# A change to a kernel

A Trainium2 kernel in raw Bass. Each change is traced through the code before it is run; then its result is given, and at the end why.

## The inputs

From the reference program:

~~~python
kernel_name = 'mk_early_fusion_d1_tok_img768_r4_32d4cd'
~~~

The reference program's inputs, by name, type and shape:

~~~text
x: float32 [8, 3, 64, 64]
txt: float32 [8, 128, 192]
L0_tok_W0: float32 [64, 48]
L0_tok_b0: float32 [64]
L0_tok_W1: float32 [64, 192]
L0_tok_b1: float32 [64]
L0_tok_W2: float32 [64, 768]
L0_tok_b2: float32 [64]
L0_tok_Wf: float32 [192, 192]
L0_tok_bf: float32 [192]
L0_tok_idx0: int32 [4096]
L0_tok_idx1: int32 [1024]
L0_tok_idx2: int32 [256]
L0_attn_w_qkv: float32 [12, 3, 192, 64]
L0_attn_w_o: float32 [768, 192]
L0_ffn_Wr: float32 [8, 192]
L0_ffn_Wi: float32 [8, 768, 192]
L0_ffn_bi: float32 [8, 768]
L0_ffn_Wo: float32 [8, 192, 768]
L0_ffn_bo: float32 [8, 192]
~~~

## The kernel

This version passes the check below. Parts that the changes do not touch are left out, as marked.

~~~python
from contextlib import ExitStack
import numpy as np
import concourse.bass as bass
from concourse import mybir
F32 = mybir.dt.float32
F32R = mybir.dt.float32r
I32 = mybir.dt.int32
U32 = mybir.dt.uint32
ALU = mybir.AluOpType
ACT = mybir.ActivationFunctionType
AX_X = mybir.AxisListType.X
P = 128
B = 8
IMG, CH, GP = 64, 3, 16
TOK_IMG = IMG * IMG // GP
TOK_TXT = 128
SEQ = TOK_IMG + TOK_TXT
D = 192
KH = D // 2
MT = SEQ // P
NT = B * MT
NTOK = NT * P
HEADS, DH = 12, 64
NPAIR = HEADS // 2
DI = HEADS * DH
EMB = 64
E = 8
# ... lines 28 to 63 stand in the diff
    def sem(name):
        return ctx.enter_context(nc.semaphore(name))
# ... lines 66 to 72 stand in the diff
        wr = sb(ctx, "wr", [KH, 2, E])
        epsc = sb(ctx, "epsc", [P, 1])
# ... lines 75 to 80 stand in the diff
        i2 = sb(tk, "i2", [P, GP], I32)
        i2b = sb(tk, "i2b", [P, GP], I32)
# ... lines 83 to 105 left out
        at = ExitStack()
# ... lines 107 to 113 left out
        pr = [sb(at, f"pr{i}", [P, MT, SEQ]) for i in range(2)]
        pT = sb(at, "pT", [P, MT, SEQ])
        nmax = sb(at, "nmax", [P, 2, MT])
# ... lines 117 to 154 stand in the diff
        yv = [sb(mo, f"yv{u}", [P, D]) for u in range(2)]
        zc = [[sb(mo, f"z{c}{u}", [P, MT, D]) for u in range(2)] for c in range(2)]
        mo.close()
        bank = [ctx.enter_context(nc.psum_tensor(f"bank{i}", [P, 512], F32)) for i in range(8)]
        s_idx, s_const, s_g, s_i2, s_tokw, s_txt, s_moew = map(sem, (
            "indices_loaded", "constants_loaded", "patches_gathered", "level2_index_ready",
            "tokenizer_weights_loaded", "text_loaded", "expert_weights_loaded"))
        s_attw, s_xginit = sem("attention_weights_loaded"), sem("slots_initialised")
# ... lines 163 to 165 left out
        ln_chain, ln_var, ln_std, ln_rstd = sem("ln_dve_step"), sem("variances_ready"), sem("std_ready"), sem("rstd_ready")
        a_xn = sem("batch_normalised")
        x_full = [sem("projection0_ready"), sem("projection1_ready")]
        x_hi = [sem("projection0_high_part_ready"), sem("projection1_high_part_ready")]
        w_split, w_high = sem("attention_weights_split"), sem("attention_weights_high_parts")
        x_free = [sem("projection0_copied"), sem("projection1_copied")]
        s_full, s_max, exp_done = sem("scores_ready"), sem("max_ready"), [sem(f"exp_done{m}") for m in range(MT)]
        r_ready, p_ready, p_free = sem("sum_inverted"), sem("probs_ready"), [sem("probs0_used"), sem("probs1_used")]
# ... lines 174 to 186 stand in the diff
            "hidden_transpose_copied", "expert_out_ready", "expert_bias_added", "expert_out_weighted"))
        b_addr, b_dst = sem("next_addresses_copied"), sem("addresses_ready")
        y_free = [sem("result0_free"), sem("result1_free")]
# ... lines 190 to 196 stand in the diff
            if kt == 0:
                return oT[0:KH, 2 * part:2 * part + 2, :].rearrange("p a b -> p (a b)")
            return v[0:KH, part, :]
        @block.sync
        def _(sp):
# ... lines 202 to 215 left out
            sp.dma_start(bf_bc[:], bf.broadcast_to([P, D])).then_inc(s_tokw, 16)
            for b in range(B):
# ... lines 218 to 244 stand in the diff
            sp.wait_ge(b_x, NBLK + 2)
            for b in range(B):
# ... lines 247 to 249 left out
                for c in range(2):
                    src = z[c * NTOK + b * SEQ:c * NTOK + (b + 1) * SEQ, :].rearrange("(m p) d -> p m d", p=P)
# ... lines 252 to 259 left out
        def _(pool):
# ... lines 261 to 274 left out
            for i in range(GP):
                pool.indirect_dma_start(out=g2[:, i, :], out_offset=None, in_=xp2,
                                        in_offset=bass.IndirectOffsetOnAxis(ap=i2[:, i:i + 1], axis=0)).then_inc(s_g, 16)
            pool.wait_ge(t_h, 16)
            for i in range(2):
# ... lines 280 to 296 stand in the diff
                    pool.nop(nofuse=True)
                    pool.indirect_dma_start(out=z, out_offset=bass.IndirectOffsetOnAxis(ap=dst[u][:, 0:1].bitcast(I32), axis=0),
                                            in_=yv[u][:], in_offset=None).then_inc(b_scat[u], 16)
# ... lines 300 to 302 left out
        def _(pe):
# ... lines 304 to 371 left out
            PB = [bank[0], bank[1]]
# ... lines 373 to 375 left out
            pe.wait_ge(s_attw, 16 * 7)
# ... lines 377 to 383 stand in the diff
                    last = pe.matmul(o, lhsT(kt, a), rhs(kt, c), start=i == 0, stop=i == len(steps_) - 1)
# ... lines 385 to 407 left out
            def transpose_probs(b, n, j):
                e = n * MT + j
                pe.wait_ge(t_free[e % 2], b * (HEADS * MT // 2) + e // 2 + PRIMED)
# ... lines 411 to 417 stand in the diff
                    transpose_tokens(b, b + 1)
                elif n == 9:
                    fills.settled(b)
                    project(b, 0, 0)
# ... lines 422 to 427 stand in the diff
                for j in range(2):
# ... lines 429 to 432 left out
            project(0, 1, 1)
# ... lines 434 to 451 stand in the diff
                    for j in range(MT):
                        e = n * MT + j
                        pe.wait_ge(t_free[e % 2], b * (HEADS * MT // 2) + e // 2 + 1 + PRIMED)
# ... lines 455 to 464 left out
                for m in range(MT):
                    o = PB[fills.next(m % 2, b)]
                    for p in range(NPAIR):
# ... lines 468 to 492 stand in the diff
                pe.wait_ge(b_xev, n + PRIMED)
# ... lines 494 to 496 left out
            def hidden(n, u, expert):
                pe.wait_ge(b_xev, n + 1 + PRIMED)
                for f in range(2):
                    cols = bass.ds(expert * F + f * FH, FH)
                    pe.matmul(HB[f][:, 0:FH], xT[u][0:KH, 0, :], wi[0:KH, 0, cols], start=True, stop=False)
# ... lines 502 to 507 stand in the diff
            block_transpose(0, 0)
# ... lines 509 to 530 left out
        def _(act):
# ... lines 532 to 564 left out
            act.activation(rstd[:], mv[:, :, 1], ACT.Sqrt, bias=epsc[:]).then_inc(ln_std, 1)
            for kt in range(2):
                for part in range(3):
# ... lines 568 to 574 stand in the diff
            def tokens(b):
# ... lines 576 to 584 left out
            def projected(b, p, j):
                full(j, b)
                if j == 0:
                    act.activation(qT[p % 2][0][:], bank[0][:, 0:SEQ], ACT.Copy, scale=DH ** -0.5).then_inc(x_hi[0], 1)
# ... lines 589 to 595 stand in the diff
                    tokens(b)
                elif n == 9:
                    projected(b, 0, 0)
# ... lines 599 to 604 stand in the diff
                               accum_out=rsum[:, n % 2, m:m + 1]).then_inc(exp_done[m], 1)
# ... lines 606 to 612 left out
            projected(0, 1, 0)
# ... lines 614 to 621 stand in the diff
                        e = n * MT + j
                        act.wait_ge(t_full, b * HEADS * MT + e + 1)
# ... lines 624 to 648 stand in the diff
            with act.Fori(0, NBLK // 2) as i:
# ... lines 650 to 654 left out
        def _(dve):
# ... lines 656 to 670 left out
            def layer_stats(done):
                for t in range(NT + MT):
                    last = dve.bn_stats(stats[:, t, :], h[:, t, :])
                last.then_inc(ln_chain, 1)
                dve.wait_ge(ln_chain, done)
                for t in range(NT + MT):
                    last = dve.bn_aggr(mv[:, t, :], stats[:, t, :])
                last.then_inc(ln_var, 1)
                dve.wait_ge(ln_var, done)
# ... lines 680 to 683 left out
            dve.wait_ge(ln_rstd, 1)
            for kt in range(2):
                for part in range(3):
# ... lines 687 to 694 stand in the diff
                seen.n[j] += 1
            def full(j, b):
                dve.wait_ge(x_full[j], seen.done(j, b) + 1)
                seen.n[j] += 1
# ... lines 699 to 714 left out
            def projected(b, p, j):
                high(j, b)
                if j == 0:
                    dve.scalar_tensor_tensor(out=qT[p % 2][1][:], in0=bank[0][:, 0:SEQ], scalar=DH ** -0.5, in1=qT[p % 2][0][:].bitcast(F32),
                                             op0=ALU.mult, op1=ALU.subtract).then_inc(x_free[0], 1)
                else:
# ... lines 721 to 727 stand in the diff
                    tokens(b)
                elif n == 9:
                    projected(b, 0, 0)
# ... lines 731 to 736 stand in the diff
            def pair_copied(b, p):
                dve.wait_ge(o_full, b * NPAIR + p + 1)
                dve.tensor_copy(oT[:, p, :], bank[7][:, 0:SEQ]).then_inc(o_free, 1)
# ... lines 740 to 756 left out
# ... lines 757 to 765 stand in the diff
                        row_max(b, n + 1, m)
# ... lines 767 to 780 stand in the diff
                for m in range(MT):
                    full(m % 2, b)
                    t = b * MT + m
# ... lines 784 to 862 stand in the diff
                dve.tensor_copy(xT[u][0:KH, :, :], bank[6][0:KH, 0:2 * P].rearrange("p (k n) -> p k n", k=2)).then_inc(b_xev, 1)
            def address_copy(u, it):
                dve.wait_ge(b_load[u], 16 * (it + 1))
# ... lines 866 to 902 left out
def shape_constants():
    a1 = interpolation(64, TOK_IMG)
    a2 = interpolation(16, TOK_IMG)
    big = np.zeros((P, B, TOK_IMG), np.float32)
    for b in range(B):
# ... lines 908 to 925 stand in the diff
# ... lines 926 to 955 left out
    given, aps = {}, {}
    for name, value in arrays.items():
# ... lines 958 to 965 stand in the diff
    return result.results[0]["out_0"]
~~~

## The check

Each version is built for the chip and then run in the instruction-level simulator with its race detector on. The run must end, and the outputs must be finite and agree with the reference within bounds. A version can fail by a data race, a semaphore race, a deadlock, NaN or inf, wrong values, a read of memory that it has not written, or a refusal by the build. The simulator fills memory that was never written with NaN and refuses most reads of bytes that still belong to an earlier tile.

## Change 1, to the kernel above

~~~diff
--- before.py
+++ after.py
@@ -28,36 +28,43 @@
 F = 768
 FT = F // P
 FH = F // 2
+REGION = NTOK + P
 NBLK = 2 * NT + E
 NBLK_LOADED = NBLK + 4
+SPARE = NBLK_LOADED - 2 * NT
+SLOTS = E * REGION + SPARE * P
 ROW = D + 2
 EPS = 1e-5
 PRIMED = 1
 class FillCount:
-    def __init__(self, engine, free, ahead, per_batch):
-        self.engine, self.free, self.n = engine, free, [0, 0]
-        self.ahead, self.per_batch, self.in_loop = ahead, per_batch, False
+    def __init__(self, engine, free=None):
+        self.engine, self.free = engine, free
+        self.n, self.step_start, self.before, self.batch_first = [0, 0], [0, 0], None, None
     def enter_loop(self):
-        assert self.n == list(self.ahead)
-        self.in_loop, self.n = True, [0, 0]
+        self.before, self.n = self.n, [0, 0]
     def leave_loop(self):
-        assert self.n == list(self.per_batch)
+        self.n = [self.before[j] + (B - 1) * self.n[j] for j in range(2)]
+        self.before = None
+    def count(self, j, b, n, per_batch):
+        return n if self.before is None else (b - 1) * per_batch[j] + self.before[j] + n
     def done(self, j, b):
-        if not self.in_loop:
-            return self.n[j]
-        return b * self.per_batch[j] + self.ahead[j] + self.n[j]
+        return self.count(j, b, self.n[j], self.per_batch)
     def next(self, j, b):
         self.engine.wait_ge(self.free[j], self.done(j, b) + PRIMED)
         self.n[j] += 1
         return j
-    def settled(self, b, but=(0, 0)):
+    def settled(self, b):
         for j in range(2):
-            self.engine.wait_ge(self.free[j], self.done(j, b) - but[j] + PRIMED)
-FILLS = ((6, 6), (12, 11))
-SPLIT_FILLS = ((3, 3), (7, 7))
+            self.engine.wait_ge(self.free[j], self.done(j, b) + PRIMED)
+    def settled_before_step(self, b):
+        for j in range(2):
+            self.engine.wait_ge(self.free[j], self.count(j, b, self.step_start[j], self.per_batch) + PRIMED)
+    per_batch = (14, 13)
+class SplitCount(FillCount):
+    per_batch = (7, 7)
 def fused_layer_kernel(nc, xp0, xp1, xp2, txt, W0T, b0, W1T, b1, W2T, b2, WfT, bf, idx0, idx1, idx2,
                        wqkv, wo, WrT, WiT, bi, WoT, bo, base2, ident_c, tri_c, A1, A2, expert_of, keep,
-                       block_no, dest_c, xg_init, xg, z, out):
+                       region_c, place_c, block_no, dest_c, pad_rows, spare_rows, xg, z, out):
     ctx = ExitStack()
     def sb(stack, name, shape, dt=F32):
         return stack.enter_context(nc.sbuf_tensor(name, shape, dt))
@@ -66,7 +73,6 @@
     with ctx:
         h = sb(ctx, "h", [P, NT + MT, D])
         wi = sb(ctx, "wi", [KH + 1, 2, E * F])
-        wo2 = sb(ctx, "wo2", [P, E * FT, D])
         ident = sb(ctx, "ident", [P, P])
         tri = sb(ctx, "tri", [P, P])
         ones = sb(ctx, "ones", [P, P])
@@ -75,6 +81,14 @@
         stats = sb(ctx, "stats", [P, NT + MT, 6])
         mv = sb(ctx, "mv", [P, NT + MT, 2])
         rstd = sb(ctx, "rstd", [P, NT + MT])
+        dest = sb(ctx, "dest", [P, 2, NT], I32)
+        eo = sb(ctx, "eo", [P, E, MT])
+        kp = sb(ctx, "kp", [P, E * MT])
+        place = sb(ctx, "place", [P, 1])
+        nxt = sb(ctx, "nxt", [P, E])
+        bn = sb(ctx, "bn", [1, NBLK_LOADED, E])
+        bex = sb(ctx, "bex", [1, NBLK_LOADED], I32)
+        brow = sb(ctx, "brow", [1, NBLK_LOADED], I32)
         tk = ExitStack()
         i0 = sb(tk, "i0", [P, 2, GP], I32)
         i1 = sb(tk, "i1", [64, GP], I32)
@@ -117,38 +131,39 @@
         rsum = sb(at, "rsum", [P, 2, MT])
         rinv = sb(at, "rinv", [P, 2, MT])
         oT = sb(at, "oT", [P, NPAIR, SEQ])
+        rows = [sb(at, f"rows{c}", [P, MT, ROW]) for c in range(2)]
+        xt = sb(at, "xt", [KH, 2, SEQ])
+        mv2 = sb(at, "mv2", [P, MT, 2])
+        rs = sb(at, "rs", [P, 4, MT])
+        rsi = sb(at, "rsi", [P, MT], I32)
+        logits = sb(at, "logits", [P, MT, E])
+        mx8 = sb(at, "mx8", [P, MT, 8])
+        ix8 = sb(at, "ix8", [P, MT, 8], U32)
+        ixf = sb(at, "ixf", [P, 2, MT])
+        m01 = sb(at, "m01", [P, 2, E, MT])
+        msum = sb(at, "msum", [P, E * MT])
+        rank = sb(at, "rank", [P, 2, E * MT])
+        inc = sb(at, "inc", [P, E * MT])
+        slotf = sb(at, "slotf", [P, 2, MT])
+        sloti = sb(at, "sloti", [P, 2, MT], I32)
+        wts = sb(at, "wts", [P, 2, MT])
+        tmp = sb(at, "tmp", [P, 2, E * MT])
+        base = sb(at, "base", [P, E])
+        nbi = sb(at, "nbi", [P, E], I32)
+        nbf = sb(at, "nbf", [P, E])
+        binc = sb(at, "binc", [P, E])
+        padf = sb(at, "padf", [P, E])
+        padi = sb(at, "padi", [P, E], I32)
+        pads = sb(at, "pads", [P, E, ROW])
+        bcmp = sb(at, "bcmp", [1, NBLK_LOADED, E])
+        bexf = sb(at, "bexf", [1, NBLK_LOADED])
         at.close()
         mo = ExitStack()
+        wo2 = sb(mo, "wo2", [P, E * FT, D])
         bo_bc = sb(mo, "bo_bc", [P, E * D])
-        xn = [sb(mo, f"xn{c}", [P, NT, ROW]) for c in range(2)]
-        st = sb(mo, "st", [P, 4, D])
-        xt = sb(mo, "xt", [KH, 2, 4 * P])
-        logits = sb(mo, "logits", [P, NT, E])
-        mx8 = sb(mo, "mx8", [P, NT, 8])
-        ix8 = sb(mo, "ix8", [P, NT, 8], U32)
-        ixf = sb(mo, "ixf", [P, 2, NT])
-        eo = sb(mo, "eo", [P, E, NT])
-        kp = sb(mo, "kp", [P, E * NT])
-        bn = sb(mo, "bn", [1, NBLK_LOADED, E])
-        m01 = sb(mo, "m01", [P, 2, E, NT])
-        msum = sb(mo, "msum", [P, E * NT])
-        tot = sb(mo, "tot", [P, E * NT])
-        inc = sb(mo, "inc", [P, E * NT])
-        nbi = sb(mo, "nbi", [P, E], I32)
-        nbf = sb(mo, "nbf", [P, E])
-        binc = sb(mo, "binc", [P, E])
-        base = sb(mo, "base", [P, E])
-        slotf = sb(mo, "slotf", [P, 2, NT])
-        sloti = sb(mo, "sloti", [P, 2, NT], I32)
-        wts = sb(mo, "wts", [P, 2, NT])
-        tmp = sb(mo, "tmp", [P, E * NT])
-        bcmp = sb(mo, "bcmp", [1, NBLK_LOADED, E])
-        bexf = sb(mo, "bexf", [1, NBLK_LOADED])
-        bex = sb(mo, "bex", [1, NBLK_LOADED], I32)
         xr = [sb(mo, f"xr{u}", [P, ROW]) for u in range(2)]
         dst = [sb(mo, f"dst{u}", [P, 2]) for u in range(2)]
         dst_next = [sb(mo, f"dst_next{u}", [P, 2]) for u in range(2)]
-        dest = sb(mo, "dest", [P, 2, NT], I32)
         xT = [sb(mo, f"xT{u}", [KH + 1, 2, P]) for u in range(2)]
         hs = sb(mo, "hs", [P, F])
         hT = sb(mo, "hT", [P, FT, P])
@@ -174,13 +189,12 @@
         t_full, t_free = sem("probs_transposed"), [sem("transpose0_copied"), sem("transpose1_copied")]
         o_full, o_free = sem("head_pair_ready"), sem("head_pair_copied")
         h_done = sem("attention_added")
-        r_ln, r_copy, r_T, r_Tev, r_log, r_logev = map(sem, (
-            "router_input_ready", "routed_rows_copied", "router_input_transposed", "router_transpose_copied",
-            "logits_ready", "logits_copied"))
-        r_chain, r_d, r_e, r_m, r_cnt, r_slot, r_blk = map(sem, (
-            "router_dve_step", "logit_gap_ready", "gap_exp_ready", "choice_masks_ready", "ranks_ready", "slots_ready",
-            "block_experts_ready"))
-        s_scat = sem("rows_scattered")
+        r_ln, r_copy, r_gap, r_exp, r_masks, r_slot, r_free, r_end, r_blk = map(sem, (
+            "router_input_ready", "routed_rows_copied", "logit_gap_ready", "gap_exp_ready", "choice_masks_ready",
+            "slots_ready", "routed_rows_free", "pad_slots_ready", "block_experts_ready"))
+        r_chain = sem("router_dve_step")
+        s_scat, s_pads = sem("rows_scattered"), sem("padding_scattered")
+        s_rconst, s_rpad = sem("router_constants_loaded"), sem("padding_rows_loaded")
         b_load = [sem("block_loaded0"), sem("block_loaded1")]
         b_x, b_xev, b_h, b_g, b_t, b_tev, b_y, b_yev, b_yw = map(sem, (
             "block_transposed", "block_transpose_copied", "hidden_ready", "gelu_done", "hidden_transposed",
@@ -190,7 +204,7 @@
         b_scat = [sem("result_scattered0"), sem("result_scattered1")]
         z_load = [sem("results_loaded0"), sem("results_loaded1")]
         z_chain, z_sum, z_out = sem("first_result_added"), sem("output_tile_ready"), sem("output_stored")
-        primed = [*x_free, *exp_done, *p_free, *t_free, o_free, r_T, r_Tev, r_logev, r_copy, b_xev, b_tev, b_yev, *y_free]
+        primed = [*x_free, *exp_done, *p_free, *t_free, o_free, r_free, b_xev, b_tev, b_yev, *y_free]
         block = ctx.enter_context(nc.Block())
         h_flat = h[:].rearrange("p t d -> p (t d)")
         def staged(kt, part):
@@ -218,27 +232,32 @@
                 sp.dma_start(h[:, b * MT + 2, :], txt[b]).then_inc(s_txt, 16)
             sp.dma_start(wi[0:KH, :, :], WiT).then_inc(s_moew, 16)
             sp.dma_start(wi[KH:KH + 1, 1, :], bi).then_inc(s_moew, 16)
-            sp.dma_start(wo2[:], WoT).then_inc(s_moew, 16)
-            sp.dma_start(xg, xg_init).then_inc(s_xginit, 16)
+            for dst_, src in ((eo, expert_of), (kp, keep), (nxt, region_c), (place, place_c), (bn, block_no), (dest, dest_c)):
+                sp.dma_start(dst_[:], src).then_inc(s_rconst, 16)
+            sp.dma_start(xg[E * REGION:SLOTS, :], spare_rows).then_inc(s_xginit, 16)
             sp.wait_ge(t_h, 16)
             for kt in range(2):
                 for part in range(3):
                     sp.dma_start(staged(kt, part), wqkv[:, kt, part * DI:(part + 1) * DI]).then_inc(s_attw, 16)
             sp.dma_start(wot[:], wo).then_inc(s_attw, 16)
+            sp.dma_start(pads[:], pad_rows).then_inc(s_rpad, 16)
             sp.wait_ge(h_done, B * MT)
+            sp.dma_start(wo2[:], WoT).then_inc(s_moew, 16)
             sp.dma_start(bo_bc[:], bo.broadcast_to([P, E * D])).then_inc(s_moew, 16)
-            sp.dma_start(eo[:], expert_of).then_inc(s_attw, 16)
-            sp.dma_start(kp[:], keep).then_inc(s_attw, 16)
-            sp.dma_start(bn[:], block_no).then_inc(s_attw, 16)
-            sp.dma_start(dest[:], dest_c).then_inc(s_attw, 16)
+            sp.wait_ge(s_xginit, 16)
             sp.wait_ge(s_scat, 16 * 2 * NT)
+            sp.wait_ge(s_pads, 16 * E)
+            sp.wait_ge(r_blk, 1)
+            def first_slot(n):
+                return sp.value_load(brow[0:1, bass.ds(n, 1)], min_val=0, max_val=SLOTS - P)
             for u in range(2):
-                sp.dma_start(xr[u][:], xg[u * P:(u + 1) * P, :]).then_inc(b_load[u], 16)
+                sp.dma_start(xr[u][:], xg[bass.ds(first_slot(u), P), :]).then_inc(b_load[u], 16)
             with sp.Fori(0, NBLK // 2) as i:
                 for u in range(2):
+                    slot = first_slot(2 * i + 2 + u)
                     sp.wait_ge(b_x, 2 * i + u + 1)
                     sp.wait_ge(b_addr, 2 * i + u + 1)
-                    sp.dma_start(xr[u][:], xg[bass.ds((2 * i + 2 + u) * P, P), :]).then_inc(b_load[u], 16)
+                    sp.dma_start(xr[u][:], xg[bass.ds(slot, P), :]).then_inc(b_load[u], 16)
             for u in range(2):
                 sp.wait_ge(b_scat[u], 16 * (NBLK // 2))
                 sp.wait_ge(b_load[u], 16 * (NBLK // 2 + 1))
@@ -280,17 +299,27 @@
                 for s in range(2):
                     pool.memset(kz[i][0][s][DH:P, :].bitcast(F32), 0.0).then_inc(s_setup, 1)
                     pool.memset(kz[i][1][s][0:DH, :].bitcast(F32), 0.0).then_inc(s_setup, 1)
+            def scatter_rows(r):
+                pool.wait_ge(r_copy, r + 1)
+                pool.wait_ge(r_slot, r + 1)
+                pool.nop(nofuse=True)
+                for c in range(2):
+                    for m in range(MT):
+                        pool.indirect_dma_start(out=xg, out_offset=bass.IndirectOffsetOnAxis(ap=sloti[:, c, m:m + 1], axis=0),
+                                                in_=rows[c][:, m, :], in_offset=None).then_inc(s_scat, 16)
+                pool.wait_ge(s_scat, 16 * 2 * MT * (r + 1) if isinstance(r, int) else r * (16 * 2 * MT) + 16 * 2 * MT)
+                pool.sem_inc(r_free, 1)
+            with pool.Fori(1, B) as b:
+                scatter_rows(b - 1)
+            scatter_rows(B - 1)
+            pool.wait_ge(s_rpad, 16)
+            pool.wait_ge(r_end, 1)
+            for e in range(E):
+                pool.indirect_dma_start(out=xg, out_offset=bass.IndirectOffsetOnAxis(ap=padi[:, e:e + 1], axis=0),
+                                        in_=pads[:, e, :], in_offset=None).then_inc(s_pads, 16)
             pool.wait_ge(h_done, B * MT)
             for u in range(2):
                 pool.memset(xT[u][KH:KH + 1, 1, :], 1.0).then_inc(s_setup, 1)
-            pool.wait_ge(s_xginit, 16)
-            pool.wait_ge(r_slot, 1)
-            pool.wait_ge(r_ln, 6)
-            pool.wait_ge(r_copy, 6 + PRIMED)
-            for c in range(2):
-                for t in range(NT):
-                    pool.indirect_dma_start(out=xg, out_offset=bass.IndirectOffsetOnAxis(ap=sloti[:, c, t:t + 1], axis=0),
-                                            in_=xn[c][:, t, :], in_offset=None).then_inc(s_scat, 16)
             with pool.Fori(0, NBLK // 2) as i:
                 for u in range(2):
                     pool.wait_ge(b_yw, 2 * i + u + 1)
@@ -377,7 +406,7 @@
             pe.wait_ge(w_split, 6)
             pe.wait_ge(s_setup, 11)
             PARTS = ((0, 0), (0, 1), (1, 0))
-            fills = FillCount(pe, x_free, *FILLS)
+            fills = FillCount(pe, x_free)
             def split_product(o, lhsT, rhs, kts):
                 steps_ = [(kt, a, c) for kt in range(kts) for a, c in PARTS]
                 for i, (kt, a, c) in enumerate(steps_):
@@ -411,7 +440,29 @@
                 for m in range(MT):
                     last = pe.transpose(TB[e % 2][:, m * P:(m + 1) * P], pr[n % 2][:, m, j * P:(j + 1) * P], ident[:])
                 last.then_inc(t_full, 1)
-            def fill(b, n):
+            def route_transpose(b, r, kt):
+                pe.wait_ge(r_ln, r + 1)
+                o = PB[fills.next(kt, b)]
+                for m in range(MT):
+                    last = pe.transpose(o[0:KH, m * P:(m + 1) * P], rows[0][:, m, kt * KH:(kt + 1) * KH], ident[:])
+                last.then_inc(x_full[kt], 1)
+            def route_logits(b):
+                o = PB[fills.next(1, b)]
+                for m in range(MT):
+                    for kt in range(2):
+                        last = pe.matmul(o[:, m * E:(m + 1) * E], xt[:, kt, m * P:(m + 1) * P], wr[:, kt, :],
+                                         start=kt == 0, stop=kt == 1)
+                last.then_inc(x_full[1], 1)
+            def route_rank(b, r):
+                pe.wait_ge(r_masks, r + 1)
+                o = PB[fills.next(0, b)]
+                pe.matmul(o[:, 0:E * MT], tri[:], msum[:], start=True, stop=True)
+                pe.matmul(o[:, E * MT:2 * E * MT], ones[:], msum[:], start=True, stop=True).then_inc(x_full[0], 1)
+            def fill(b, n, route):
+                if route and n == 6:
+                    fills.settled_before_step(b)
+                    route_logits(b)
+                fills.step_start = list(fills.n)
                 if n <= 7:
                     project(b, n // 2 + 2, n % 2)
                 elif n == 8:
@@ -422,6 +473,13 @@
                     project(b, 0, 1)
                 elif n == 10:
                     project(b, 1, 0)
+                if route:
+                    if n == 3:
+                        route_transpose(b, b - 1, 0)
+                    elif n == 4:
+                        route_transpose(b, b - 1, 1)
+                    elif n == 11:
+                        route_rank(b, b - 1)
             transpose_tokens(0, 0)
             fills.settled(0)
             for m in range(MT):
@@ -434,18 +492,17 @@
             fills.settled(0)
             for m in range(MT):
                 score(0, 0, m)
-            fills.enter_loop()
-            with pe.Fori(0, B) as b:
+            def batch(b, route):
                 for n in range(HEADS):
                     p = n // 2
                     if n % 2 == 1:
-                        fills.settled(b, (1, 1 if n == 9 else 0))
+                        fills.settled_before_step(b)
                     for m in range(MT):
                         score(b, n + 1, m)
                     pe.wait_ge(p_ready, b * HEADS + n + 1)
                     transpose_probs(b, n, 0)
                     transpose_probs(b, n, 1)
-                    fill(b, n)
+                    fill(b, n, route)
                     transpose_probs(b, n, 2)
                     if n % 2 == 0:
                         pe.wait_ge(o_free, b * NPAIR + p + PRIMED)
@@ -468,25 +525,16 @@
                         last = pe.matmul(o[:, 0:D], oT[:, p, m * P:(m + 1) * P], wot[:, p, :], start=p == 0, stop=p == NPAIR - 1)
                     last.then_inc(x_full[m % 2], 1)
                 project(b, 1, 1)
-                fills.leave_loop()
-            pe.wait_ge(h_done, B * MT)
-            with pe.Fori(0, NT // 4) as g:
-                pe.wait_ge(r_ln, g + 1)
-                pe.wait_ge(r_Tev, 2 * g + PRIMED)
-                for kt in range(2):
-                    for j in range(4):
-                        last = pe.transpose(bank[kt][0:KH, j * P:(j + 1) * P], st[:, j, kt * KH:(kt + 1) * KH], ident[:])
-                    last.then_inc(r_T, 1)
-                pe.wait_ge(r_Tev, 2 * g + 2 + PRIMED)
-                pe.wait_ge(r_logev, g + PRIMED)
-                for j in range(4):
-                    for kt in range(2):
-                        last = pe.matmul(bank[2][:, j * E:(j + 1) * E], xt[:, kt, j * P:(j + 1) * P], wr[:, kt, :],
-                                         start=kt == 0, stop=kt == 1)
-                last.then_inc(r_log, 1)
-            pe.wait_ge(r_m, 1)
-            pe.matmul(bank[0][:, 0:E * NT], tri[:], msum[:], start=True, stop=True)
-            pe.matmul(bank[1][:, 0:E * NT], ones[:], msum[:], start=True, stop=True).then_inc(r_cnt, 1)
+            batch(0, route=False)
+            fills.enter_loop()
+            with pe.Fori(1, B) as b:
+                batch(b, route=True)
+            fills.leave_loop()
+            for kt in range(2):
+                route_transpose(B, B - 1, kt)
+            fills.settled(B)
+            route_logits(B)
+            route_rank(B, B - 1)
             HB, TT, YB, XB = bank[0:2], bank[2:4], bank[4:6], bank[6]
             def block_transpose(n, u):
                 pe.wait_ge(b_load[u], 16 * ((n - u) // 2 + 1) if isinstance(n, int) else 8 * (n - u) + 16)
@@ -502,6 +550,7 @@
                     pe.matmul(HB[f][:, 0:FH], xT[u][:, 1, :], wi[:, 1, cols], start=False, stop=True).then_inc(b_h, 1)
             def expert_of_block(n):
                 return pe.value_load(bex[0:1, bass.ds(n, 1)], min_val=0, max_val=E - 1)
+            fills.settled(B)
             pe.wait_ge(s_moew, 64)
             pe.wait_ge(s_setup, 13)
             pe.wait_ge(r_blk, 1)
@@ -568,7 +617,7 @@
                     if kt == part == 0:
                         act.wait_ge(s_attw, 16 * 7)
                     act.activation(wq[0][:, kt, part * DI:(part + 1) * DI], staged(kt, part), ACT.Copy).then_inc(w_high, 1)
-            seen = FillCount(act, None, *FILLS)
+            seen = FillCount(act)
             def full(j, b):
                 act.wait_ge(x_full[j], seen.done(j, b) + 1)
                 seen.n[j] += 1
@@ -589,7 +638,10 @@
                 else:
                     act.activation(kz[p % 2][0][0][0:DH, :], bank[1][0:DH, 0:SEQ], ACT.Copy)
                     act.activation(kz[p % 2][1][0][DH:P, :], bank[1][DH:P, 0:SEQ], ACT.Copy).then_inc(x_hi[1], 1)
-            def fill_copied(b, n):
+            def route_transposed(b, r, kt):
+                full(kt, b)
+                act.activation(xt[:, kt, :], bank[kt][0:KH, 0:SEQ], ACT.Copy).then_inc(x_free[kt], 1)
+            def fill_copied(b, n, route):
                 if n <= 7:
                     projected(b, n // 2 + 2, n % 2)
                 elif n == 8:
@@ -599,6 +651,15 @@
                     projected(b, 0, 1)
                 elif n == 10:
                     projected(b, 1, 0)
+                if route:
+                    if n == 3:
+                        route_transposed(b, b - 1, 0)
+                    elif n == 4:
+                        route_transposed(b, b - 1, 1)
+                    elif n == 6:
+                        seen.n[1] += 1
+                    elif n == 11:
+                        seen.n[0] += 1
             def exp(b, n, m):
                 act.wait_ge(s_max, b * HEADS * MT + n * MT + m + 1)
                 act.activation(pr[n % 2][:, m, :], bank[2 + m][:, 0:SEQ], ACT.Exp, bias=nmax[:, n % 2, m:m + 1],
@@ -614,8 +675,13 @@
             projected(0, 1, 1)
             for m in range(MT):
                 exp(0, 0, m)
-            seen.enter_loop()
-            with act.Fori(0, B) as b:
+            def copy_rows(r):
+                act.wait_ge(r_ln, r + 1)
+                act.activation(rows[1][:, :, 0:D], rows[0][:, :, 0:D], ACT.Copy).then_inc(r_copy, 1)
+            def gap_exp(r):
+                act.wait_ge(r_gap, r + 1)
+                act.activation(wts[:, 1, :], wts[:, 0, :], ACT.Exp).then_inc(r_exp, 1)
+            def batch(b, route):
                 for n in range(HEADS):
                     act.wait_ge(p_free[(n + 1) % 2], b * (HEADS // 2) + (n + 1) // 2 + PRIMED)
                     for j in range(2):
@@ -624,25 +690,26 @@
                         act.activation(pT[:, j, :], bank[5 + e % 2][:, 0:SEQ], ACT.Copy).then_inc(t_free[e % 2], 1)
                         exp(b, n + 1, j)
                     exp(b, n + 1, 2)
-                    fill_copied(b, n)
+                    fill_copied(b, n, route)
+                    if route and n == 2:
+                        copy_rows(b - 1)
+                    elif route and n == 9:
+                        gap_exp(b - 1)
                 for m in range(MT):
                     for j in range(2):
                         values(b, m, j)
                 for m in range(MT):
                     seen.n[m % 2] += 1
                 projected(b, 1, 1)
-                seen.leave_loop()
-            act.wait_ge(ln_var, 2)
-            act.activation(rstd[:], mv[:, :, 1], ACT.Sqrt, bias=epsc[:]).then_inc(ln_std, 1)
-            with act.Fori(0, NT // 4) as g:
-                act.wait_ge(r_T, 2 * g + 1 + PRIMED)
-                act.activation(xt[:, 0, :], bank[0][0:KH, :], ACT.Copy).then_inc(r_Tev, 1)
-                act.wait_ge(r_ln, g + 1)
-                for c in range(2):
-                    last = act.activation(xn[c][:, bass.ds(g * 4, 4), 0:D], st[:], ACT.Copy)
-                last.then_inc(r_copy, 1)
-            act.wait_ge(r_d, 1)
-            act.activation(wts[:, 1, :], wts[:, 0, :], ACT.Exp).then_inc(r_e, 1)
+            batch(0, route=False)
+            seen.enter_loop()
+            with act.Fori(1, B) as b:
+                batch(b, route=True)
+            seen.leave_loop()
+            for kt in range(2):
+                route_transposed(B, B - 1, kt)
+            copy_rows(B - 1)
+            gap_exp(B - 1)
             for f in range(2):
                 act.wait_ge(b_h, f + 1)
                 act.activation(hs[:, f * FH:(f + 1) * FH], bank[f][:, 0:FH], ACT.Gelu).then_inc(b_g, 1)
@@ -687,8 +754,8 @@
                     dve.wait_ge(w_high, kt * 3 + part + 1)
                     cols = slice(part * DI, (part + 1) * DI)
                     dve.tensor_tensor(wq[1][:, kt, cols], staged(kt, part), wq[0][:, kt, cols].bitcast(F32), ALU.subtract).then_inc(w_split, 1)
-            seen = FillCount(dve, None, *FILLS)
-            highs = FillCount(dve, None, *SPLIT_FILLS)
+            seen = FillCount(dve)
+            highs = SplitCount(dve)
             def high(j, b):
                 dve.wait_ge(x_hi[j], highs.done(j, b) + 1)
                 highs.n[j] += 1
@@ -721,7 +788,86 @@
                     for i, rows in ((0, slice(0, DH)), (1, slice(DH, P))):
                         last = dve.tensor_tensor(kz[p % 2][i][1][rows, :], bank[1][rows, 0:SEQ], kz[p % 2][i][0][rows, :].bitcast(F32), ALU.subtract)
                     last.then_inc(x_free[1], 1)
-            def fill_copied(b, n):
+            steps = [0]
+            STEPS = 33
+            def step(instruction, r, last=False):
+                steps[0] += 1
+                instruction.then_inc(r_chain, 1)
+                dve.wait_ge(r_chain, r * STEPS + steps[0])
+            def route_norm(r):
+                steps[0] = 0
+                v_, y, q, w = (rs[:, i, :] for i in range(4))
+                for m in range(MT):
+                    t = r * MT + m
+                    last = dve.bn_stats(stats[:, m, :], h_flat[:, bass.ds(t * D, D)])
+                step(last, r)
+                dve.nop(nofuse=True)
+                for m in range(MT):
+                    last = dve.bn_aggr(mv2[:, m, :], stats[:, m, :])
+                step(last, r)
+                step(dve.tensor_scalar(v_, mv2[:, :, 1], EPS, None, ALU.add), r)
+                step(dve.tensor_scalar(rsi[:], v_.bitcast(I32), 1, None, ALU.logical_shift_right), r)
+                step(dve.tensor_scalar(rsi[:], rsi[:], -1.0, float(0x5f3759df), ALU.mult, ALU.add), r)
+                for it in range(4):
+                    guess = rsi[:].bitcast(F32) if it == 0 else y
+                    step(dve.tensor_tensor(q, guess, guess, ALU.mult), r)
+                    step(dve.tensor_tensor(q, q, v_, ALU.mult), r)
+                    step(dve.tensor_scalar(q, q, -0.5, 1.5, ALU.mult, ALU.add), r)
+                    step(dve.tensor_tensor(y, guess, q, ALU.mult), r)
+            def route_rows(r):
+                dve.wait_ge(r_free, r + PRIMED)
+                for m in range(MT):
+                    t = r * MT + m
+                    last = dve.tensor_scalar(rows[0][:, m, 0:D], h_flat[:, bass.ds(t * D, D)], mv2[:, m, 0:1], rs[:, 1, m:m + 1],
+                                             ALU.subtract, ALU.mult)
+                last.then_inc(r_ln, 1)
+            def route_choose(b, r):
+                full(1, b)
+                dve.tensor_copy(logits[:].rearrange("p t e -> p (t e)"), bank[1][:, 0:MT * E]).then_inc(x_free[1], 1)
+                dve.wait_ge(x_free[1], seen.done(1, b) + PRIMED)
+                dve.nop(nofuse=True)
+                for m in range(MT):
+                    last = dve.max(mx8[:, m, :], logits[:, m, :])
+                step(last, r)
+                dve.nop(nofuse=True)
+                for m in range(MT):
+                    last = dve.max_index(ix8[:, m, :], mx8[:, m, :], logits[:, m, :])
+                step(last, r)
+                dve.tensor_tensor(wts[:, 0, :], mx8[:, :, 1], mx8[:, :, 0], ALU.subtract).then_inc(r_gap, 1)
+                for c in range(2):
+                    last = dve.tensor_copy(ixf[:, c, :], ix8[:, :, c])
+                step(last, r)
+                for c in range(2):
+                    last = dve.tensor_tensor(m01[:, c], eo[:], ixf[:, c:c + 1, :].broadcast_to([P, E, MT]), ALU.is_equal)
+                step(last, r)
+                dve.tensor_tensor(msum[:], m01[:, 0].rearrange("p e t -> p (e t)"), m01[:, 1].rearrange("p e t -> p (e t)"), ALU.add).then_inc(r_masks, 1)
+            def route_weights(r):
+                dve.wait_ge(r_exp, r + 1)
+                step(dve.tensor_scalar(wts[:, 0, :], wts[:, 1, :], 1.0, None, ALU.add), r)
+                step(dve.reciprocal(wts[:, 0, :], wts[:, 0, :]), r)
+                dve.tensor_copy(rows[0][:, :, D + 1], wts[:, 0, :])
+                dve.tensor_tensor(rows[1][:, :, D + 1], wts[:, 1, :], wts[:, 0, :], ALU.mult)
+                for c in range(2):
+                    dve.tensor_copy(rows[c][:, :, D].bitcast(I32), dest[:, c, bass.ds(r * MT, MT)])
+            def route_slots(b, r):
+                full(0, b)
+                dve.tensor_copy(rank[:].rearrange("p a n -> p (a n)"), bank[0][:, 0:2 * E * MT]).then_inc(x_free[0], 1)
+                dve.wait_ge(x_free[0], seen.done(0, b) + PRIMED)
+                step(dve.tensor_tensor_scan(inc[:], kp[:], rank[:, 1, :], 0.0, ALU.mult, ALU.add), r)
+                tmp0 = tmp[:, 0, :]
+                step(dve.tensor_tensor(tmp0, inc[:], rank[:, 1, :], ALU.subtract), r)
+                step(dve.tensor_tensor(rank[:, 0, :], tmp0, rank[:, 0, :], ALU.add), r)
+                rank3 = rank[:, 0, :].rearrange("p (e t) -> p e t", e=E)
+                step(dve.tensor_tensor(rank3, rank3, nxt[:].rearrange("p (e o) -> p e o", o=1).broadcast_to([P, E, MT]), ALU.add), r)
+                dve.tensor_tensor(nxt[:], nxt[:], inc[:].rearrange("p (e t) -> p e t", e=E)[:, :, MT - 1], ALU.add)
+                for c in range(2):
+                    last = dve.tensor_tensor(tmp[:, c, :], rank[:, 0, :], m01[:, c].rearrange("p e t -> p (e t)"), ALU.mult)
+                step(last, r)
+                for c in range(2):
+                    last = dve.tensor_reduce(slotf[:, c, :], tmp[:, c, :].rearrange("p (e t) -> p t e", e=E), AX_X, ALU.add)
+                step(last, r)
+                dve.tensor_copy(sloti[:], slotf[:]).then_inc(r_slot, 1)
+            def fill_copied(b, n, route):
                 if n <= 7:
                     projected(b, n // 2 + 2, n % 2)
                 elif n == 8:
@@ -731,6 +877,15 @@
                     projected(b, 0, 1)
                 elif n == 10:
                     projected(b, 1, 0)
+                if route:
+                    if n == 3:
+                        seen.n[0] += 1
+                    elif n == 4:
+                        seen.n[1] += 1
+                    elif n == 6:
+                        route_choose(b, b - 1)
+                    elif n == 11:
+                        route_slots(b, b - 1)
             def row_max(b, n, m):
                 dve.wait_ge(s_full, b * HEADS * MT + n * MT + m + 1)
                 dve.tensor_reduce(nmax[:, n % 2, m:m + 1], bank[2 + m][:, 0:SEQ], AX_X, ALU.max, negate=True).then_inc(s_max, 1)
@@ -757,9 +912,8 @@
             for m in range(MT):
                 row_max(0, 0, m)
             normalise(0, 0)
-            seen.enter_loop()
-            highs.enter_loop()
-            with dve.Fori(0, B) as b:
+            dve.wait_ge(s_rconst, 16 * 6)
+            def batch(b, route):
                 for n in range(HEADS):
                     p = n // 2
                     for m in range(MT):
@@ -767,14 +921,22 @@
                     if n % 2 == 0 and n > 0:
                         pair_copied(b, p - 1)
                     if n > 0:
-                        fill_copied(b, n - 1)
+                        fill_copied(b, n - 1, route)
                     e = n * MT + 2
                     dve.wait_ge(t_full, b * HEADS * MT + e + 1)
                     dve.tensor_copy(pT[:, 2, :], bank[5 + e % 2][:, 0:SEQ]).then_inc(t_free[e % 2], 1)
                     normalise(b, n + 1)
                     if n == 6:
                         normalised(b + 1)
+                    if route:
+                        if n == 0:
+                            route_norm(b - 1)
+                        elif n == 1:
+                            route_rows(b - 1)
+                        elif n == 10:
+                            route_weights(b - 1)
                 pair_copied(b, NPAIR - 1)
+                fill_copied(b, HEADS - 1, route)
                 for m in range(MT):
                     for j in range(2):
                         values(b, m, j)
@@ -784,79 +946,44 @@
                     dst_ = h_flat[:, bass.ds(t * D, D)]
                     dve.tensor_tensor(dst_, dst_, bank[m % 2][:, 0:D], ALU.add).then_inc(x_free[m % 2], 1)
                 projected(b, 1, 1)
-                seen.leave_loop()
-                highs.leave_loop()
+            batch(0, route=False)
+            seen.enter_loop()
+            highs.enter_loop()
+            with dve.Fori(1, B) as b:
+                batch(b, route=True)
+                assert tuple(seen.n) == seen.per_batch and tuple(highs.n) == highs.per_batch
+                assert steps[0] == STEPS
+            seen.leave_loop()
+            highs.leave_loop()
             for j in range(2):
-                dve.wait_ge(x_free[j], FILLS[0][j] + B * FILLS[1][j] + PRIMED)
+                dve.wait_ge(x_free[j], seen.n[j] + PRIMED)
             dve.wait_ge(p_ready, B * HEADS + 1)
             dve.engine_nop().then_inc(h_done, B * MT)
-            layer_stats(2)
-            dve.wait_ge(ln_std, 2)
-            dve.reciprocal(rstd[:], rstd[:]).then_inc(ln_rstd, 1)
-            dve.wait_ge(ln_rstd, 2)
-            with dve.Fori(0, NT // 4) as g:
-                dve.wait_ge(r_T, 2 * g + PRIMED)
-                dve.wait_ge(r_copy, g + PRIMED)
-                for j in range(4):
-                    t = g * 4 + j
-                    last = dve.tensor_scalar(st[:, j, :], h_flat[:, bass.ds(t * D, D)], mv[:, bass.ds(t, 1), 0:1].rearrange("p o d -> p (o d)"),
-                                             rstd[:, bass.ds(t, 1)], ALU.subtract, ALU.mult)
-                last.then_inc(r_ln, 1)
-                dve.wait_ge(r_T, 2 * g + 2 + PRIMED)
-                dve.tensor_copy(xt[:, 1, :], bank[1][0:KH, :]).then_inc(r_Tev, 1)
-                dve.wait_ge(r_log, g + 1)
-                dve.tensor_copy(logits[:, bass.ds(g * 4, 4), :].rearrange("p t e -> p (t e)"), bank[2][:, 0:4 * E]).then_inc(r_logev, 1)
-            dve.wait_ge(r_logev, NT // 4 + PRIMED)
-            steps = [0]
-            def step(instruction):
-                steps[0] += 1
-                instruction.then_inc(r_chain, 1)
-                dve.wait_ge(r_chain, steps[0])
-            for t in range(NT):
-                last = dve.max(mx8[:, t, :], logits[:, t, :])
-            step(last)
-            for t in range(NT):
-                last = dve.max_index(ix8[:, t, :], mx8[:, t, :], logits[:, t, :])
-            step(last)
-            dve.tensor_tensor(wts[:, 0, :], mx8[:, :, 1], mx8[:, :, 0], ALU.subtract).then_inc(r_d, 1)
-            dve.wait_ge(s_attw, 16 * 11)
-            for c in range(2):
-                last = dve.tensor_copy(ixf[:, c, :], ix8[:, :, c])
-            step(last)
-            for c in range(2):
-                last = dve.tensor_tensor(m01[:, c], eo[:], ixf[:, c:c + 1, :].broadcast_to([P, E, NT]), ALU.is_equal)
-            step(last)
-            dve.tensor_tensor(msum[:], m01[:, 0].rearrange("p e t -> p (e t)"), m01[:, 1].rearrange("p e t -> p (e t)"), ALU.add).then_inc(r_m, 1)
-            dve.wait_ge(r_e, 1)
-            step(dve.tensor_scalar(wts[:, 0, :], wts[:, 1, :], 1.0, None, ALU.add))
-            step(dve.reciprocal(wts[:, 0, :], wts[:, 0, :]))
-            step(dve.tensor_tensor(wts[:, 1, :], wts[:, 1, :], wts[:, 0, :], ALU.mult))
-            for c in range(2):
-                dve.tensor_copy(xn[c][:, :, D + 1], wts[:, c, :])
-                last = dve.tensor_copy(xn[c][:, :, D].bitcast(I32), dest[:, c, :])
-            step(last)
-            dve.wait_ge(r_cnt, 1)
-            step(dve.tensor_copy(tot[:], bank[1][:, 0:E * NT]))
-            step(dve.tensor_tensor_scan(inc[:], kp[:], tot[:], 0.0, ALU.mult, ALU.add))
-            n_e = inc[:].rearrange("p (e t) -> p e t", e=E)[:, :, NT - 1]
-            step(dve.tensor_scalar(nbi[:], n_e, float(P - 1), None, ALU.add))
-            step(dve.tensor_scalar(nbi[:], nbi[:], 7, None, ALU.logical_shift_right))
-            step(dve.tensor_copy(nbf[:], nbi[:]))
-            step(dve.tensor_tensor_scan(binc[:], ones[:, 0:E], nbf[:], 0.0, ALU.mult, ALU.add))
-            step(dve.tensor_tensor(base[:], binc[:], nbf[:], ALU.subtract))
-            step(dve.tensor_scalar(base[:], base[:], float(P), None, ALU.mult))
-            step(dve.tensor_tensor(inc[:], inc[:], tot[:], ALU.subtract))
-            step(dve.tensor_tensor(inc[:], inc[:], bank[0][:, 0:E * NT], ALU.add))
-            inc3 = inc[:].rearrange("p (e t) -> p e t", e=E)
-            step(dve.tensor_tensor(inc3, inc3, base[:].rearrange("p (e o) -> p e o", o=1).broadcast_to([P, E, NT]), ALU.add))
-            for c in range(2):
-                step(dve.tensor_tensor(tmp[:], inc[:], m01[:, c].rearrange("p e t -> p (e t)"), ALU.mult))
-                step(dve.tensor_reduce(slotf[:, c, :], tmp[:].rearrange("p (e t) -> p t e", e=E), AX_X, ALU.add))
-            dve.tensor_copy(sloti[:], slotf[:]).then_inc(r_slot, 1)
-            step(dve.tensor_tensor(bcmp[:], binc[0:1, :].rearrange("p (o e) -> p o e", o=1).broadcast_to([1, NBLK_LOADED, E]), bn[:], ALU.is_le))
-            step(dve.tensor_reduce(bexf[:], bcmp[:], AX_X, ALU.add))
-            step(dve.tensor_scalar(bexf[:], bexf[:], float(E - 1), None, ALU.min))
-            step(dve.tensor_copy(bex[:], bexf[:]))
+            r = B - 1
+            route_norm(r)
+            route_rows(r)
+            seen.n = [seen.n[j] + 1 for j in range(2)]
+            route_choose(B, r)
+            route_weights(r)
+            route_slots(B, r)
+            last = dve.tensor_scalar(padf[:], nxt[:], place[:], None, ALU.add)
+            step(last, r)
+            dve.tensor_copy(padi[:], padf[:]).then_inc(r_end, 1)
+            step(dve.tensor_scalar(base[:], eo[:, :, 0], -float(REGION), float(P - 1), ALU.mult, ALU.add), r)
+            step(dve.tensor_tensor(nbi[:], nxt[:], base[:], ALU.add), r)
+            step(dve.tensor_scalar(nbi[:], nbi[:], 7, None, ALU.logical_shift_right), r)
+            step(dve.tensor_copy(nbf[:], nbi[:]), r)
+            step(dve.tensor_tensor_scan(binc[:], ones[:, 0:E], nbf[:], 0.0, ALU.mult, ALU.add), r)
+            step(dve.tensor_tensor(bcmp[:], binc[0:1, :].rearrange("p (o e) -> p o e", o=1).broadcast_to([1, NBLK_LOADED, E]), bn[:], ALU.is_le), r)
+            step(dve.tensor_reduce(bexf[:], bcmp[:], AX_X, ALU.add), r)
+            step(dve.tensor_scalar(bexf[:], bexf[:], float(E - 1), None, ALU.min), r)
+            step(dve.tensor_copy(bex[:], bexf[:]), r)
+            step(dve.tensor_scalar(nbf[:], nbf[:], -float(P), float(REGION), ALU.mult, ALU.add), r)
+            step(dve.tensor_tensor(bcmp[:], bcmp[:], nbf[0:1, :].rearrange("p (o e) -> p o e", o=1).broadcast_to([1, NBLK_LOADED, E]), ALU.mult), r)
+            step(dve.tensor_reduce(bexf[:], bcmp[:], AX_X, ALU.add), r)
+            step(dve.tensor_scalar(bn[:, :, 0], bn[:, :, 0], float(P), None, ALU.mult), r)
+            step(dve.tensor_tensor(bexf[:], bexf[:], bn[:, :, 0], ALU.add), r)
+            step(dve.tensor_copy(brow[:], bexf[:]), r)
             dve.engine_nop().then_inc(r_blk, 1)
             def block_copy(u, it):
                 dve.wait_ge(b_x, 2 * it + u + 1)
@@ -908,18 +1035,23 @@
         big[16 * b:16 * b + 16, b] = a2
     p = np.arange(P)
     dest = np.stack([c * NTOK + np.arange(NT)[None, :] * P + p[:, None] for c in range(2)], 1).astype(np.int32)
-    xg = np.zeros((NBLK_LOADED * P, ROW), np.float32)
-    xg[:, D] = (2 * NTOK + np.arange(NBLK_LOADED * P)).astype(np.int32).view(np.float32)
+    pads = np.zeros((P, E, ROW), np.float32)
+    pads[:, :, D] = (2 * NTOK + np.arange(E)[None, :] * P + p[:, None]).astype(np.int32).view(np.float32)
+    spare = np.zeros((SPARE * P, ROW), np.float32)
+    spare[:, D] = (2 * NTOK + E * P + np.arange(SPARE * P)).astype(np.int32).view(np.float32)
     return {
         "base2": np.repeat((256 * (p // 16)).astype(np.int32)[:, None], GP, 1),
         "ident_c": np.eye(P, dtype=np.float32),
         "tri_c": np.triu(np.ones((P, P), np.float32), 1),
         "A1": a1, "A2": big,
-        "expert_of": np.broadcast_to(np.arange(E, dtype=np.float32)[None, :, None], (P, E, NT)).copy(),
-        "keep": np.broadcast_to((np.arange(E * NT) % NT != 0).astype(np.float32), (P, E * NT)).copy(),
+        "expert_of": np.broadcast_to(np.arange(E, dtype=np.float32)[None, :, None], (P, E, MT)).copy(),
+        "keep": np.broadcast_to((np.arange(E * MT) % MT != 0).astype(np.float32), (P, E * MT)).copy(),
         "block_no": np.broadcast_to(np.arange(NBLK_LOADED, dtype=np.float32)[None, :, None], (1, NBLK_LOADED, E)).copy(),
         "dest_c": dest,
-        "xg_init": xg,
+        "region_c": np.broadcast_to(REGION * np.arange(E, dtype=np.float32)[None, :], (P, E)).copy(),
+        "place_c": p.astype(np.float32)[:, None],
+        "pad_rows": pads,
+        "spare_rows": spare,
     }
 def kernel(x, txt, L0_tok_W0, L0_tok_b0, L0_tok_W1, L0_tok_b1, L0_tok_W2, L0_tok_b2, L0_tok_Wf, L0_tok_bf,
            L0_tok_idx0, L0_tok_idx1, L0_tok_idx2, L0_attn_w_qkv, L0_attn_w_o, L0_ffn_Wr, L0_ffn_Wi, L0_ffn_bi,
@@ -958,8 +1090,8 @@
         value = np.ascontiguousarray(value)
         given["in_" + name] = value
         aps[name] = nc.dram_tensor("in_" + name, value.shape, mybir.dt.from_np(value.dtype), kind="ExternalInput").ap()
-    aps["xg"] = nc.dram_tensor("routed_rows", (NBLK_LOADED * P, ROW), F32, kind="Internal").ap()
-    aps["z"] = nc.dram_tensor("routed_results", (2 * NTOK + NBLK_LOADED * P, D), F32, kind="Internal").ap()
+    aps["xg"] = nc.dram_tensor("routed_rows", (SLOTS, ROW), F32, kind="Internal").ap()
+    aps["z"] = nc.dram_tensor("routed_results", (2 * NTOK + (E + SPARE) * P, D), F32, kind="Internal").ap()
     aps["out"] = nc.dram_tensor("out_0", (B, SEQ, D), F32, kind="ExternalOutput").ap()
     fused_layer_kernel(nc, **aps)
     result = run_bass_kernel_spmd(nc, [given], core_ids=[0])
~~~

### Trace

1. The diff, hunk by hunk.
- Constants: `REGION` = 3200, `SPARE` = 60-48 = 12, `SLOTS` = 27136.
- `FillCount` is rewritten: `per_batch` (14, 13), and (7, 7) for splits.
- SBUF: `wo2` moves to `mo`; `dest`, `eo`, `kp`, `nxt`, `bn`, `bex`, `brow` go to the long-lived stack; `rows`, `xt`, `pads` and other router buffers go to the tail of `at`.
- Semaphores: `r_free`, `r_gap`, `r_masks`, `r_end`, `s_rconst`, `s_rpad`, `s_pads` are new; the primed list changes.
- SP: constants, spare rows, pads, late `wo2`, block loads addressed from `brow`.
- Pool: one scatter group per batch, then pad scatters.
- PE, ACT, DVE: batch 0 is peeled, `Fori(1, B)` routes batch b-1, and a tail routes the last batch.
- Host: matching tables, a larger `xg` and a smaller `z`.

2. Fill counts. Ahead is (6, 6). A plain batch adds (12, 11), so `before` = (18, 17). Routing adds bank 0 at n=3 and n=11, and bank 1 at n=4 and n=6: (14, 13), matching `per_batch`. For b=1 the base is 18; for b=4 it is 3*14+18 = 60; after `leave_loop` it is 18+98 = 116 and 17+91 = 108. DVE adds the same counts, bank 0 at 3 and 11, bank 1 at 4 and 6; ACT likewise. All three agree.

3. Does `settled_before_step` still cover the scores? At n=3, `score(4)` needs pair 2, filled at n=0 and 1; `step_start` was taken at the start of `fill(2)`. At n=9 pair 5 (n=6, 7) precedes `fill(8)`. At n=11 pair 0 (n=9) precedes `fill(10)`. At n=1 the snapshot is from `fill(0)`, after the previous batch's `project(b, 1, 1)`. For `route_logits` at n=6 the snapshot is from `fill(5)`, which includes both `xt` transposes. Covered.

4. Can different increments meet an `x_free` wait? ACT and DVE both increment, but `fills.next` waits for the prior release before refilling that bank, so at most one release per bank is outstanding. No ambiguity remains.

5. Deadlock in a middle batch, b=4, r=3. DVE increments `r_ln` at the end of n=1; PE needs it at n=3, ACT at n=2. `route_rows` waits `r_free` >= 4: one primed plus Pool's increments for r=0..2. Pool needs `r_slot` and `r_copy` of r=2, which batch 3 gave. PE at n=6 needs bank 1's n=5 fill released; DVE does this in `fill_copied(5)` at its n=6, before its `t_full` wait for that head. `r_gap` and `r_masks` come at DVE n=7; ACT runs `gap_exp` at n=9, DVE uses it at n=10, PE ranks at n=11. DVE reads ranks after pair 5, before `values`, in PE's order. No cycle appears.

6. `route_norm` at DVE n=0 reads `h` rows that DVE wrote at the end of the previous batch. Is the m=2 write ordered? Its `x_free[0]` increment is awaited by PE in `fill(0)`, which precedes `transpose_probs(b, n, 2)`, and DVE waits for that transpose through `t_full` before `route_norm`. The m=1 write is awaited by PE before `project(b, 1, 1)`. The last batch has explicit `x_free[j]` waits. The read is ordered.

7. `STEPS`. Norm: 2+3+16 = 21. Choose: max, index, `ixf`, `m01` = 4. Weights: 2. Slots: scan, subtract, add, add, product, reduce = 6. The sum is 33. The update of `nxt` carries no increment, but later DVE instructions are waited for before its next read, and the Trainium skill (the PSUM page) calls VectorE's queue strict FIFO.

8. Reuse of the router buffers. `rows` and `sloti` for r+1 are rewritten only after `r_free`, which follows full scatter completion: 96 per batch, so waits of 96, 192, ..., 768. Only one group is in flight, so the shared-semaphore hazard that the Trainium skill's DMA page describes does not arise: each wait needs the full count of everything issued. SP's 16*2*24 = 768 agrees. `xt`: ACT's `full` comes after PE's previous logits. `msum` is rewritten after the previous rank result was read. ACT writes columns 0:D of `rows[1]`, DVE columns D and D+1: disjoint.

9. After `h_done`, the `mo` region is loaded while `at` router buffers still live. Do they overlap? Per partition, `wo2` is 48*192*4 = 36864, `bo_bc` 6144, `zc` 9216, `hs` and `hT` 6144, and the other visible `mo` tiles a few KiB: about 65 KB. Before `rows`, `at` holds visible `pr` 9216, `pT` 4608, `oT` 9216, and in left-out lines `wot` (4608), `wq` (two of 18432), `kz` (12288), `qT` (6144) and `v` (9216), whose sizes follow from their use: over 90 KB. With both stacks starting at one base, the tail lies beyond `mo`. The declarations of lines 107 to 113 are left out, so this rests on those inferred sizes.

10. Space. The long-lived part loses 36864 bytes; `at` gains `rows` 4656, `pads` 6208, `xt` 3072, `bcmp` 1920 and small tiles, about 18 KB. The peak falls. The load of `pads` follows `sp.wait_ge(t_h, 16)`.

11. Newton reciprocal root: the integer is taken through fp32, losing low bits of a guess only; four iterations restore accuracy. `tensor_scalar` order is multiply then add, giving magic minus half. Sound.

12. Slots. The scan resets every `MT` through `keep`; exclusive total plus triangular rank plus `nxt` gives a unique slot. Values stay below 27136, exact in fp32. Pads fill `nxt`+0..127; a count of 3072 plus 128 just fits `REGION`. For block n of expert x, the sum gives x*3200 + 128*(n - earlier blocks). Past the total it gives 8*3200 + 128*(n - total). Total is at least 48, so at most 11, within `SPARE` 12. SP's last load is block 57, under 60. `z` has (8+12)*128 extra rows for distinct destinations.

13. `xg` writers. Spare rows occupy 25600 and above, scatters stay below, so dropping Pool's `s_xginit` wait is harmless; SP waits `s_xginit`, `s_scat` 768, `s_pads` 128 and `r_blk` before reading. `s_rconst` is 6*16. `s_moew` is still 4*16.

14. PSUM in the tail. PE fills 116→117 and 108→109, logits 110, rank 118. DVE waits `x_full[1]` >= 110 and `x_full[0]` >= 118. The two rank matmuls share bank 0 in disjoint columns; each is a finished group, and the Trainium skill's PSUM page says the second start clears bits, not data. `fills.settled(B)` precedes hidden use of banks 0 and 1. Block loads wait for `h_done`, so bank 6 is drained.

15. Weighing. No fault was met. The riskiest new access is the `wo2` load beside live router tiles, closed by `at`'s prefix being larger than `mo`; next is the `h` reread, closed by the `t_full` wait. The forecast is a pass, with residual doubt about the left-out allocations.

Verdict before the run: it passes the check (chance of passing: 80 in 100).

### Result

The version deadlocked.

~~~text
DeadlockException: Deadlock detected!
simulate(): machine quiescent with 7 timeline(s) still parked — deadlock:
  Core 0: PE waits for DVE, DVE waits for PE.
  The program has branches, so an instruction said to be still to come may never run.
  Core 0: PE is stuck at I-1776 (RegisterAlu, just before kernel.py:413): projection1_copied (Sem126) is 22 and must be >= 23. DVE I-3720 (TensorTensor, kernel.py:789) adds 1 on each pass of its loop, and DVE is stuck in that loop at I-3913; 14 more instructions would add to it.
  Core 0: DVE is stuck at I-3913 (TensorReduce, kernel.py:891): scores_ready (Sem127) is 60 and must be >= 61. PE I-1403 (Matmult, kernel.py:413) adds 1 on each pass of its loop, and PE is stuck in that loop at I-1776; 35 more instructions would add to it.
  Core 0: ACT is stuck at I-2937 (Activation, kernel.py:690): probs_transposed (Sem136) is 57 and must be >= 58. PE I-1422 (Matmult, kernel.py:441) adds 1 on each pass of its loop, and PE is stuck in that loop at I-1776; 35 more instructions would add to it.
  Core 0: SP is stuck at I-104 (DMACopy, kernel.py:245): attention_added (Sem141) is 0 and must be >= 24. DVE I-4217 (ISA, kernel.py:961) would add 24, but comes 154 instructions after I-3913, where DVE is stuck.
  Core 0: PL is stuck at I-475 (EventSemaphore, just before kernel.py:308): slots_ready (Sem147) is 0 and must be >= 1. DVE I-4160 (TensorCopy, kernel.py:869) would add 1, but comes 132 instructions after I-3913, where DVE is stuck; 1 more instruction would add to it.
~~~

## Trying a fix

PE waits for `x_free[1]` >= 23 and sees 22; DVE waits for `s_full` 61, which is 36 + 8*3 + 1: `row_max(1, 8, 0)` at n=7. So PE is at n=7, in `settled_before_step`, ahead of `score(b, 8, m)`. Bank 1's fills in this batch are n=1, 3, 4, 5 and the logits at n=6. In `fill(6)`, `route_logits` runs before `fills.step_start = list(fills.n)`, so the snapshot is 5 and the wait is 17 + 5 + 1 = 23. The fifth release is in `route_choose`, which DVE reaches after `row_max(1, 8, m)`, which needs those scores. The snapshot has to exclude the logits, while the wait before `route_logits` keeps the snapshot from `fill(5)`. The other routing fills follow their step's snapshot, so no other place needs the change.

~~~diff
--- before.py
+++ after.py
@@ -460,8 +460,10 @@
                 pe.matmul(o[:, E * MT:2 * E * MT], ones[:], msum[:], start=True, stop=True).then_inc(x_full[0], 1)
             def fill(b, n, route):
-                if route and n == 6:
+                logits_due = route and n == 6
+                if logits_due:
                     fills.settled_before_step(b)
+                fills.step_start = list(fills.n)
+                if logits_due:
                     route_logits(b)
-                fills.step_start = list(fills.n)
                 if n <= 7:
                     project(b, n // 2 + 2, n % 2)
~~~

At n=7 PE now waits for 17 + 4 + 1 = 22, already reached, and for 23 on bank 0. Both cover pair 4, filled at n=4 and n=5. The logits are still released before `project(b, 5, 1)` refills bank 1, and DVE does that before its `t_full` wait. Fill totals and space stay the same. The remaining risk is a fault in the routed tail or the inferred overlap of `wo2` with router tiles, which the deadlock hid. Chance of passing: 77 in 100.

The patched version passed the check.

The pass confirms that the wait at n=7 closed the cycle, and shows that the deadlock hid no second fault that the check finds; the patched version was not run on a chip. The patch cures the fault. It gives up no overlap and no part of the change: `route_logits(b)` keeps its place before the step's `project`, and its own wait still uses the snapshot from `fill(5)`. No other place needs mending.

## Why change 1 failed

The deciding rule comes from the code's wait counts: a wait may demand only releases that the other engine can reach without output that stands behind that wait. Before the change, `fills.settled(b, (1, 1 if n == 9 else 0))` kept to this at n = 7: it left out bank 0's newest fill, and bank 1 had no logits fill. A chip would hang too: the Trainium skill's page on debugging hangs names unsatisfiable semaphore waits as a cause.

The trace in hindsight. Steps 3 and 5 went wrong. Step 3 checked the scores at n = 1, 3, 9 and 11 and the logits at n = 6, but skipped n = 7, the only odd step whose snapshot follows a routing fill made in the same `fill` call. It also asked only whether the wait covers enough, never whether it demands a release that DVE gives later.

Step 5 followed the n = 5 release into DVE's n = 6, then jumped to `r_gap` and `r_masks` "at DVE n=7" and ended "No cycle appears". It did not compare `route_choose` with `row_max(b, n + 1, m)`, which stands before it in DVE's printed `batch`. Step 2's counts were right and only had to be carried to n = 7. Step 15's "No fault was met" falls with them.

To carry over. When work is slotted into a software pipeline and a wait uses a snapshot of a fill counter, compute the value it demands at every step around each added fill. Then check that the consumer's matching release does not stand behind the very output that the producer issues after that wait.
